# A change to a kernel

A Trainium2 kernel in raw Bass. Each change is traced through the code before it is run; then its result is given, and at the end why.

## The inputs

From the reference program:

~~~python
kernel_name = 'mk_macaron_d1_jaxref_r4_8deaf8'
~~~

The reference program's inputs, by name, type and shape:

~~~text
L0_attn_h: float32 [2, 2048, 256]
L0_attn_down_w: float32 [64, 256]
L0_attn_up_w: float32 [256, 64]
L0_attn_conv_w: float32 [3, 64, 4]
L0_attn_conv_b: float32 [3, 64]
L0_attn_Wr_w: float32 [3, 64, 64]
L0_attn_Wr_b: float32 [3, 64]
L0_attn_Wi_w: float32 [3, 64, 64]
L0_attn_Wi_b: float32 [3, 64]
L0_attn_log_a: float32 [3, 64]
L0_attn_out_w: float32 [3, 64, 64]
L0_attn_norm_w: float32 [3, 64]
L0_ffn_Wr: float32 [256, 8]
L0_ffn_br: float32 [8]
L0_ffn_ln_g: float32 [256]
L0_ffn_ln_b: float32 [256]
L0_ffn_W1: float32 [8, 256, 1024]
L0_ffn_b1: float32 [8, 1024]
L0_ffn_W2: float32 [8, 1024, 256]
L0_ffn_b2: float32 [8, 256]
~~~

## The kernel

This version passes the check below. Parts that the changes do not touch are left out, as marked.

~~~python
from contextlib import ExitStack, nullcontext
import concourse.bass as bass
from concourse import mybir
ALU = mybir.AluOpType
ACT = mybir.ActivationFunctionType
F32 = mybir.dt.float32
BF16 = mybir.dt.bfloat16
I32 = mybir.dt.int32
AX = mybir.AxisListType
ds = bass.ds
P = 128
# ... lines 12 to 67 stand in the diff
    NT = NB * L // P
    NC = 4
    HC = NC // 2
    TPC = L // NC // P
    CH = L // NC
    KD = D // P
    E = router_w.shape[1]
    F = w1_in.shape[2]
    FC = F // P
    NL, DO = conv_b.shape
    T = NB * L
    NTH = NT // 2
    TH = T // 2
    FFNS = 2
    REGION = T + P
# ... lines 83 to 101 stand in the diff
    TABLES = [(p, s) for p in range(FFNS) for s in range(len(COUNT[p]))]
    EAGER = 4
    LATER = E - EAGER
    W1S = 3
    WE = KD * F
    C_MEAN, C_RS, C_GATE, C_ID = D, D + 1, D + 2, D + 3
# ... lines 108 to 110 left out
    assert NB * DO == P and CH == 512 and FC * D == WE and F == 1024
# ... lines 112 to 115 left out
    routed = [nc.dram_tensor(f"routed_rows{f}", [E * REGION, RW], F32, kind="Internal").ap() for f in range(FFNS)]
    x_mid = nc.dram_tensor("x_middle", [T, D], F32, kind="Internal").ap()
    with ExitStack() as ctx:
        def sb(name, shape, dt=F32):
            return ctx.enter_context(nc.sbuf_tensor(name, shape, dt))
# ... lines 121 to 126 left out
        w1 = [sb(f"w1_{i}", [P, WE]) for i in range(W1S)]
# ... lines 128 to 140 left out
        NV = E * FC + 2 * KD + 5 * NL
        vec = sb("vec", [P, NV])
        V_G, V_B = E * FC, E * FC + KD
        V_CB, V_RB, V_IB, V_LA, V_NW = (E * FC + 2 * KD + i * NL for i in range(5))
# ... lines 145 to 155 left out
        slot_no = sb("slot_no", [P, ENTRIES])
# ... lines 157 to 160 left out
        iota_i = sb("iota_i", [P, ENTRIES + 2 * E + 1], I32)
# ... lines 162 to 200 left out
        dest = sb("dest", [P, NT], I32)
# ... lines 202 to 205 left out
        cnt_i = sb("cnt_i", [P, 2 * NC * E], I32)
        seg_m = sb("seg_m", [P, (NC + 1) * E])
        seg_n = sb("seg_n", [P, NC * E])
        seg_end = sb("seg_end", [P, NC * E])
# ... lines 210 to 217 left out
        SEG = max(max(COUNT[0][0] * 3, COUNT[1][-1], 2 * max(EARLY[1])) * E, LATER * COUNT[0][0])
        beyond_s = sb("beyond", [P, SEG])
        jump_s = sb("jump", [P, SEG])
        slot_e = sb("slot_e", [P, ENTRIES])
        slot_ei = sb("slot_ei", [P, ENTRIES], I32)
        slot_v = sb("slot_v", [P, ENTRIES])
        slot_c = sb("slot_c", [P, ENTRIES])
# ... lines 225 to 237 stand in the diff
        act_t = [sb(f"act_t{s}", [P, F]) for s in range(2)]
        tri_f, ones_f = act_t[0][:, 0:P], act_t[0][:, P:2 * P]
        y_b = [sb(f"y_b{s}", [P, D]) for s in range(2)]
        res = [[sb(f"res{i}_{s}", [P, D]) for s in range(2)] for i in range(2)]
        b_in = [bank[0][:, s * D:(s + 1) * D] for s in range(2)]
        b_hid = [bank[1], bank[2]]
# ... lines 244 to 276 left out
        s_ls = sems("logits", FFNS)
        s_ex = sems("shifted_logits", FFNS)
        s_exd = sems("exponentials", FFNS)
        s_oh = sems("onehot_ready", FFNS)
        s_rk = sems("rank_ready", FFNS)
        s_ds = sems("rows_complete", FFNS)
        s_seen = sems("seen_final", FFNS)
        s_cnt = sems("counts_ready", FFNS)
        s_kept = sems("counts_kept", FFNS)
        s_tab = sem("tables_ready")
        s_sc = [sems("rows_routed0_", HC), sems("rows_routed1_", NC)]
        s_fill = sems("regions_filled", FFNS)
        s_up = sem("up_projected")
        s_add = sem("recurrence_added")
        m_pay = [sems(f"slot_rows{m}_", RING) for m in range(FFNS)]
        m_w = [sems(f"slot_weights{m}_", W1S) for m in range(FFNS)]
        m_xn = sems("slot_normalised", FFNS)
        m_xt = sems("slot_transposed", FFNS)
        m_xk = sems("slot_affine", FFNS)
        m_h = sems("first_product_half", FFNS)
        m_a = sems("activated_by_vector", FFNS)
        m_b = sems("activated_by_scalar", FFNS)
        m_y = sems("expert_out", FFNS)
        m_r = sems("result_ready", FFNS)
        m_yk = [sem(f"product_read{p}") for p in range(FFNS)]
        m_s = [sems(f"result_stored{m}_", RING) for m in range(FFNS)]
# ... lines 303 to 323 left out
        def is_pair(p, i):
            return i in PAIR_AT[p]
        def pairs_before(p, i):
            return sum(at < i for at in PAIR_AT[p])
        def entry(p, i):
            return i - pairs_before(p, i)
# ... lines 330 to 336 stand in the diff
        def slot_of(p, u):
            return next(i for i in range(SLOTS[p]) if u in loads_of(p, i))
        def rows_landed(p, i):
            both = sum(at % RING == i % RING for at in PAIR_AT[p] if at <= i)
            return (i // RING + 1 + both) * 16
        def halves_before(p, i):
# ... lines 343 to 347 left out
        def tables_at(p, s):
            return TABLES.index((p, s)) + 1
        def slots_used(eng, p):
            eng.wait_ge(s_tab, tables_at(p, len(COUNT[p]) - 1))
            return eng.value_load(tab_used[p][0:1, 0:1], min_val=FIXED[p], max_val=SLOTS[p])
# ... lines 353 to 356 left out
        def expert_of(eng, p, i):
            e = entry(p, i)
            return eng.value_load(tab_b[p][0:1, e:e + 1], min_val=0, max_val=(E - 1) * FC)
        def expert_of_half(eng, p, i, h):
            n = half_of(p, i, h)
            return eng.value_load(pair_b[p][0:1, n:n + 1], min_val=0, max_val=(E - 1) * FC)
# ... lines 363 to 365 left out
        def _(sp):
            def second_weights(e):
                sp.dma_start(w2[:, e * WE:(e + 1) * WE].rearrange("p (c d) -> p c d", c=FC),
                             w2_rows[e * F:(e + 1) * F, :].rearrange("(c p) d -> p c d", p=P)).then_inc(s_w, 16)
            def load_parameters():
                n_par = [0]
                def load(dst, src):
# ... lines 373 to 376 left out
                load(vec_rows[0:E * FC, :], b1_in.rearrange("e (c p) -> (e c) p", p=P))
                load(vec_rows[V_G:V_G + KD, :], ln_g.rearrange("(k p) -> k p", p=P))
                load(vec_rows[V_B:V_B + KD, :], ln_b.rearrange("(k p) -> k p", p=P))
                for pos, src in ((V_CB, conv_b), (V_RB, gate_r_b), (V_IB, gate_i_b), (V_LA, log_a), (V_NW, norm_w)):
                    for b in range(NB):
                        load(vec_rows[pos:pos + NL, b * DO:(b + 1) * DO], src)
                for b in range(NB):
                    load(lay_l[b * DO:(b + 1) * DO, :, 0:4], conv_w.rearrange("l c k -> c l k"))
                sp.wait_ge(s_zero, 1)
                nat = rec[:, 0:RAW_D].rearrange("p (m l i) -> p m l i", m=3, l=NL)
                for m, src in enumerate((gate_r_w, gate_i_w, out_w)):
                    for b in range(NB):
                        load(nat[b * DO:(b + 1) * DO, m, :, b * DO:(b + 1) * DO], src.rearrange("l o i -> o l i"))
                load(rec[0:DO, RAW_D:RAW_D + D], down_w)
                upn = rec[:, RAW_D + D:RAW_D + 2 * D].rearrange("p (k b i) -> p k b i", k=KD, b=NB)
                for b in range(NB):
                    load(upn[:, :, b, :], up_w.rearrange("(k p) i -> p k i", p=P))
# ... lines 394 to 401 left out
            def empty_rows(r):
                sp.dma_start(routed[r].rearrange("(e q) w -> q e w", e=E)[0:P, :, :],
                             fill[:, None, :].to_broadcast([P, E, RW])).then_inc(s_fill[r], 16)
            def second_weights_by_use(k):
                eb = sp.value_load(later[0:1, k:k + 1], min_val=EAGER * FC, max_val=(E - 1) * FC)
                sp.dma_start(w2[:, ds(eb * (WE // FC), WE)].rearrange("p (c d) -> p c d", c=FC),
                             w2_rows[ds(eb * (F // FC), F), :].rearrange("(c p) d -> p c d", p=P)).then_inc(s_wl[k], 16)
            def pair_second_weights(p, i):
                k = PAIR_AT[p].index(i)
                eb = expert_of_half(sp, p, i, 1)
                if k:
                    sp.wait_ge(m_y[p], PAIR_AT[p][k - 1] + 1)
                sp.dma_start(w2_b.rearrange("p (c d) -> p c d", c=FC),
                             w2_rows[ds(eb * (F // FC), F), :].rearrange("(c p) d -> p c d", p=P)).then_inc(s_w, 16)
            def slot_rows(p, i):
                if is_pair(p, i):
                    for h in range(2):
                        n = half_of(p, i, h)
                        row = sp.value_load(pair_row[p][0:1, n:n + 1], min_val=0, max_val=E * REGION - HALF)
                        if h == 0 and i >= RING:
                            sp.wait_ge(m_s[p][i % RING], i // RING * 16)
                        sp.dma_start(pay[p][i % RING][h * HALF:(h + 1) * HALF, :], routed[p][ds(row, HALF), :]
# ... lines 424 to 426 left out
                row = sp.value_load(tab_row[p][0:1, e:e + 1], min_val=0, max_val=E * REGION - P)
                if i >= RING:
                    sp.wait_ge(m_s[p][i % RING], i // RING * 16)
                sp.dma_start(pay[p][i % RING][:, :], routed[p][ds(row, P), :]).then_inc(m_pay[p][i % RING], 16)
            def weights(p, u):
                i = slot_of(p, u)
                if is_pair(p, i):
                    eb = expert_of_half(sp, p, i, loads_of(p, i).index(u))
                else:
                    eb = expert_of(sp, p, i)
                if u >= W1S:
                    sp.wait_ge(m_h[p], halves_before(p, slot_of(p, u - W1S)) + 2)
                sp.dma_start(w1[u % W1S][:, :].rearrange("p (k f) -> p k f", k=KD),
                             w1_rows[ds(eb * (D // FC), D), :].rearrange("(k p) f -> p k f", p=P)
                             ).then_inc(m_w[p][u % W1S], 16)
            def next_weights(p, u):
                i = slot_of(p, u)
                if i in FIRST[p]:
                    sp.wait_ge(s_tab, tables_at(p, FIRST[p].index(i)))
                weights(p, u)
            def weights_behind(p, i):
                for u in loads_of(p, i):
                    next_weights(p, u + W1S)
            def next_rows(p, i):
                if i in FIRST[p]:
                    s = FIRST[p].index(i)
# ... lines 453 to 459 left out
            def rows_behind_weights(p, i):
                for f in FIRST[p][1:]:
# ... lines 462 to 464 left out
            def rows_in_turn(p, i):
                if i not in FIRST[p][1:] and i - 1 not in FIRST[p][1:]:
# ... lines 467 to 470 left out
            def first_pass():
                n = SLOTS[0]
                for i in range(n):
                    if i + W1S == FIXED[0]:
                        used = slots_used(sp, 0)
                    if i + W1S < n:
                        with has_tile(sp, used if i + W1S >= FIXED[0] else None, 0, i + W1S):
# ... lines 478 to 480 left out
                    if i + RING - 1 < n:
                        with has_tile(sp, used if i + W1S >= FIXED[0] else None, 0, i + RING - 3):
# ... lines 483 to 488 left out
                    if i == FIRST[0][1]:
                        empty_rows(1)
                    if i in WITH:
                        for j in range(i - RING, i):
                            with has_tile(sp, used if i + W1S >= FIXED[0] else None, 0, j):
                                sp.wait_ge(m_s[0][j % RING], j // RING * 16 + 16)
                        load_x(1, WITH.index(i))
            def between_passes():
                used = slots_used(sp, 0)
                for i in range(RING - 1):
                    next_rows(1, i)
                for u in range(FIXED[0], SLOTS[0] + 1):
                    with sp.If(used == u):
                        for i in range(W1S):
                            last = max(j for j in range(u) if j % W1S == i)
                            sp.wait_ge(m_h[0], halves_before(0, last) + 2)
                            next_weights(1, i)
                        results_stored(0, u)
                load_x(1, NC - 1)
            def last_pass():
                n = SLOTS[1]
                for i in range(FIXED[1] - W1S):
                    weights_behind(1, i)
# ... lines 512 to 515 left out
                for i in range(FIXED[1] - W1S, FIXED[1]):
                    for u in loads_of(1, i):
                        if u > loads_of(1, FIXED[1] - W1S - 1)[-1] + W1S:
# ... lines 519 to 522 left out
                def tail(i):
                    with sp.If(used == i):
                        results_stored(1, i)
                    if i < n:
                        with sp.If(used > i):
                            next_weights(1, loads_of(1, i)[0])
# ... lines 529 to 537 left out
            sp.dma_start(rb_all[:, :], router_b[None, :].to_broadcast([P, E])).then_inc(s_rb, 16)
            load_x(0, 2)
            load_parameters()
            for e in range(N_PAR // 6, EAGER):
# ... lines 542 to 551 left out
            sp.dma_start(b2_all[:, :], b2_in.rearrange("e d -> (e d)")[None, :].to_broadcast([P, E * D])).then_inc(s_b2, 16)
# ... lines 553 to 557 left out
        def _(pool):
# ... lines 559 to 573 left out
            g.iota(rows_t[:, :, C_ID:C_ID + 1].bitcast(I32).rearrange("p t w -> p (t w)"), [[P, NT]], base=0,
                   channel_multiplier=1)
            g.memset(fill[:, 0:C_ID], 0.0)
            g.iota(fill[:, C_ID:C_ID + 1].bitcast(I32), [[0, 1]], base=T, channel_multiplier=1)
# ... lines 578 to 605 left out
            last_token = pool.to_reg(T - 1)
            def store(p, i):
                pool.wait_ge(m_r[p], i + 1)
                g.indirect_dma_start(
                    out=x_out if p else x_mid,
                    out_offset=bass.IndirectOffsetOnAxis(ap=pay[p][i % RING][:, C_ID:C_ID + 1].bitcast(I32), axis=0),
                    in_=res[p][i % 2][:, :], in_offset=None, bounds_check=last_token, oob_is_err=False
                ).then_inc(m_s[p][i % RING], 16)
            def beside(at):
                for k in range(SUB * at, SUB * (at + 1)):
                    for c in range(NC):
                        if k == LN_POW[c]:
                            powers(LN, c)
                        for f, m in ((0, R1), (1, R2)):
                            if k == R_POW[f][c]:
                                powers(m, c)
                            for part in range(NJ // 2):
                                if k == R_SCATTER[f][c][part]:
# ... lines 624 to 626 left out
            def first_pass():
                n = SLOTS[0]
                for i in range(n + 2):
                    if i in FIRST[0][1:]:
# ... lines 631 to 641 left out
            def last_pass():
                n = SLOTS[1]
                for i in range(FIXED[1]):
                    if i in FIRST[1]:
# ... lines 646 to 671 left out
        def _(dve):
# ... lines 673 to 677 left out
            v.tensor_copy(slot_no[:, :], iota_i[:, 0:ENTRIES])
# ... lines 679 to 709 left out
            def wide(c):
# ... lines 711 to 715 left out
                v.tensor_copy(r_a_b[c % 2].rearrange("p (j b n) -> p j b n", b=NB, n=DO),
                              rs[:, :, :, None].to_broadcast([P, TPC, NB, DO])).then_inc(r_si[c % 2], 1)
            def centre_down():
# ... lines 719 to 722 left out
                v.scalar_tensor_tensor(out=raw, in0=mean_d[0:DO, 0:1].to_broadcast([DO, D]), scalar=-1.0 / D, in1=raw,
                                       op0=ALU.mult, op1=ALU.add).then_inc(s_dnc, 1)
            def centre_router():
                dve.wait_ge(s_rt, 16)
                dve.wait_ge(s_wrc, 1)
                v.scalar_tensor_tensor(out=wr_c[:, :].rearrange("p (k w) -> p k w", k=KD)[:, :, 0:E],
                                       in0=bank[3][:, None, 0:E].to_broadcast([P, KD, E]), scalar=-1.0 / D,
# ... lines 730 to 733 left out
            def per_e(a):
                return a[:, None, :].to_broadcast([P, NJ, E])
            def per_j(a):
                return a[:, :, None].to_broadcast([P, NJ, E])
            def choose(f, c):
# ... lines 739 to 748 left out
                if f:
                    v.tensor_tensor(lgr[:, :].rearrange("p (b j e) -> p b j e", b=NB, e=E),
                                    bk[cc][1][:, NJ * E:2 * NJ * E].rearrange("p (j b e) -> p b j e", b=NB, e=E),
                                    rms_i[:, cc * NS:(cc + 1) * NS].rearrange("p (j b) -> p b j", b=NB)[:, :, :, None]
                                    .to_broadcast([P, NB, TPC, E]), ALU.mult)
# ... lines 754 to 788 left out
                v.tensor_reduce(dest_f[:, :], jx(rank), AX.X, ALU.add).then_inc(s_seen[f], 1)
                dve.drain()
                d = dest[:, :].rearrange("p (b c j) -> p b c j", b=NB, c=NC)[:, :, c, :]
                v.tensor_copy(d, dest_f[:, :].rearrange("p (b j) -> p b j", b=NB)).then_inc(s_ds[f], 1)
            def keep_counts(f, c):
                dve.wait_ge(s_cnt[f], c + 1)
# ... lines 795 to 807 stand in the diff
                                           op0=ALU.add, op1=ALU.add)
                    dve.drain()
                    v.tensor_scalar(odd_i, left, float(HALF - 1), None, ALU.add)
                    dve.drain()
                    v.tensor_scalar(odd_i, odd_i, HALF.bit_length() - 1, 1, ALU.logical_shift_right, ALU.bitwise_and)
                    dve.drain()
                    v.tensor_copy(odd, odd_i)
                    dve.drain()
                    v.scalar_tensor_tensor(out=key, in0=odd, scalar=float(2 * E), in1=e_desc[:, :], op0=ALU.mult, op1=ALU.add)
                    dve.drain()
                    v.tensor_tensor(order, key[:, None, :].to_broadcast(sq), key[:, :, None].to_broadcast(sq), ALU.is_gt)
                    dve.drain()
# ... lines 820 to 827 stand in the diff
                    dve.drain()
                    v.tensor_reduce(row, of_row, AX.X, ALU.add)
                    v.tensor_tensor(done[:, :], done[:, :], given, ALU.add)
                    v.tensor_tensor(row_done[:, :], row_done[:, :], given, ALU.add)
                    dve.drain()
                    v.tensor_tensor(of_row, of, seg_cap[:, None, 0:E].to_broadcast(of_all), ALU.mult)
                    dve.drain()
                    v.tensor_reduce(short, of_row, AX.X, ALU.add)
                    dve.drain()
                if part == 2:
                    v.tensor_tensor(of_row, of, e_desc[:, None, :].to_broadcast(of_all), ALU.mult)
# ... lines 839 to 848 stand in the diff
                    for h in range(2):
                        on = slice(h * HALF, (h + 1) * HALF)
                        v.tensor_scalar(pair_off[f][on, :], by_half[on, :, h], part_no[on, 0:1], float(T), ALU.is_gt, ALU.mult)
                    dve.drain()
            def tables(f, s, part):
                n, upto = COUNT[f][s], UPTO[f][s]
                last = s + 1 == len(COUNT[f])
                c0 = 0 if f == 0 else upto
                classes = upto + 1 - c0
# ... lines 858 to 864 stand in the diff
                jp = (jump_l if large else jump_s)[:, 0:n * (m - 1)].rearrange("p (t e) -> p t e", e=m - 1)
                def by_kind(a):
                    return a[:, 0:m].rearrange("p (k e) -> p k e", e=E)
                def for_kinds(a):
                    return a[:, None, :].to_broadcast([P, kinds, E])
                if part == 0:
# ... lines 871 to 876 left out
                    if not last:
                        v.scalar_tensor_tensor(out=seg_x[:, whole], in0=cnt_c[:, upto, :], scalar=-float(P - 1), in1=done[:, :],
# ... lines 879 to 881 left out
                    if left:
                        v.tensor_tensor(seg_x[:, 0:left].rearrange("p (c e) -> p c e", e=E), cnt_c[:, c0:c0 + left // E, :],
                                        done[:, None, :].to_broadcast([P, left // E, E]), ALU.subtract)
                        dve.drain()
                        v.tensor_scalar(seg_x[:, 0:left], seg_x[:, 0:left], 0.0, None, ALU.max)
                    v.scalar_tensor_tensor(out=by_kind(seg_cap), in0=for_kinds(cnt_c[:, upto, :]), scalar=-float(P),
                                           in1=for_kinds(e_base), op0=ALU.add, op1=ALU.add)
                    dve.drain()
                    v.tensor_scalar(cnt_i[:, 0:m], seg_x[:, 0:m], float(P - 1), None, ALU.add)
# ... lines 891 to 896 left out
                    if left and not last:
                        up = seg_m[:, E:E + left].rearrange("p (c e) -> p c e", e=E)
                        v.tensor_tensor(up, up, seg_m[:, None, E + left:2 * E + left].to_broadcast([P, left // E, E]), ALU.min)
                        dve.drain()
                    v.tensor_tensor(seg_n[:, 0:m], seg_m[:, E:E + m], seg_m[:, 0:m], ALU.subtract)
                    v.scalar_tensor_tensor(out=by_kind(seg_row), in0=by_kind(seg_m), scalar=float(P), in1=for_kinds(row_done),
                                           op0=ALU.mult, op1=ALU.add)
                    dve.drain()
                if part == 1:
                    v.tensor_tensor_scan(seg_end[:, 0:m], seg_n[:, 0:m], zero_e[:, 0:m], 0.0, ALU.add, ALU.add)
                    v.tensor_tensor(jump_c[:, 0:m - 1], seg_cap[:, 1:m], seg_cap[:, 0:m - 1], ALU.subtract)
                    dve.drain()
                    v.tensor_tensor(seg_pre[:, 0:m], seg_end[:, 0:m], seg_n[:, 0:m], ALU.subtract)
# ... lines 910 to 916 stand in the diff
                    v.tensor_reduce(slot_e[:, 0:n], bs, AX.X, ALU.add)
                    dve.drain()
                    v.tensor_tensor(jump_v[:, 0:m - 1], seg_val[:, 1:m], seg_val[:, 0:m - 1], ALU.subtract)
                    v.tensor_copy(slot_ei[:, 0:n], slot_e[:, 0:n])
                    v.tensor_scalar(slot_r[:, 0:n], slot_no[:, 0:n], float(P), seg_val[:, 0:1], ALU.mult, ALU.add)
                    dve.drain()
                    v.tensor_scalar(tb, slot_ei[:, 0:n], E - 1, FC.bit_length() - 1, ALU.bitwise_and, ALU.logical_shift_left)
                if part == 2:
                    dve.drain()
                    v.tensor_tensor(jp, bs, jump_v[:, None, 0:m - 1].to_broadcast([P, n, m - 1]), ALU.mult)
                    dve.drain()
                    v.tensor_reduce(slot_v[:, 0:n], jp, AX.X, ALU.add)
                if part == 3:
                    dve.drain()
                    v.tensor_tensor(bs, bs, jump_c[:, None, 0:m - 1].to_broadcast([P, n, m - 1]), ALU.mult)
                    dve.drain()
                    v.tensor_reduce(slot_c[:, 0:n], bs, AX.X, ALU.add)
                    v.tensor_tensor(slot_v[:, 0:n], slot_v[:, 0:n], slot_r[:, 0:n], ALU.add)
                if part == 4:
                    dve.drain()
                    v.scalar_tensor_tensor(out=slot_r[:, 0:n], in0=slot_c[:, 0:n], scalar=seg_cap[:, 0:1], in1=slot_v[:, 0:n],
                                           op0=ALU.add, op1=ALU.min)
                    dve.drain()
                    v.tensor_scalar(rw, slot_r[:, 0:n], 0.0, None, ALU.max)
                    v.tensor_tensor(slot_v[:, 0:n], slot_v[:, 0:n], slot_r[:, 0:n], ALU.subtract)
                    dve.drain()
                    v.tensor_scalar(of, slot_v[:, 0:n], part_no[:, 0:1], float(T), ALU.is_gt, ALU.mult).then_inc(s_tab, 1)
                    dve.drain()
                if part == 5:
                    v.tensor_scalar(seg_end[:, 0:m], seg_end[:, 0:m], float(n), None, ALU.min)
                    v.tensor_scalar(seg_pre[:, 0:m], seg_pre[:, 0:m], float(n), None, ALU.min)
                    dve.drain()
                    v.tensor_tensor(seg_end[:, 0:m], seg_end[:, 0:m], seg_pre[:, 0:m], ALU.subtract)
                    dve.drain()
                    v.tensor_reduce(seg_pre[:, 0:E], seg_end[:, 0:m].rearrange("p (k e) -> p e k", e=E), AX.X, ALU.add)
                    dve.drain()
                    v.scalar_tensor_tensor(out=done[:, :], in0=seg_pre[:, 0:E], scalar=float(P), in1=done[:, :],
# ... lines 954 to 959 left out
            def order_of_use():
                n = COUNT[0][0]
                uses = beyond_s[:, 0:LATER * n].rearrange("p (e t) -> p e t", e=LATER)
                pairs = jump_s[:, 0:LATER * LATER].rearrange("p (e k) -> p e k", e=LATER)
                sq = [P, LATER, LATER]
                v.tensor_copy(slot_e[:, 0:n], tab_b[0][:, 0:n])
                v.tensor_scalar(later_b, slot_no[:, 0:LATER], float(FC), float(EAGER * FC), ALU.mult, ALU.add)
                dve.drain()
                v.tensor_tensor(uses, slot_e[:, None, 0:n].to_broadcast([P, LATER, n]),
                                later_b[:, :, None].to_broadcast([P, LATER, n]), ALU.is_equal)
                dve.drain()
                v.scalar_tensor_tensor(out=uses, in0=uses, scalar=-2.0 * ENTRIES,
                                       in1=slot_no[:, None, 0:n].to_broadcast([P, LATER, n]), op0=ALU.mult, op1=ALU.add)
# ... lines 973 to 978 left out
                v.tensor_tensor(pairs, first_use[:, :, None].to_broadcast(sq), first_use[:, None, :].to_broadcast(sq), ALU.is_gt)
# ... lines 980 to 982 left out
                v.tensor_tensor(pairs, slot_no[:, 0:LATER, None].to_broadcast(sq), use_rank[:, None, :].to_broadcast(sq),
                                ALU.is_equal)
                dve.drain()
                v.tensor_tensor(pairs, pairs, later_b[:, None, :].to_broadcast(sq), ALU.mult)
# ... lines 987 to 1056 left out
            def inverse(l, c):
# ... lines 1058 to 1064 left out
                v.tensor_copy(r_a_b[cc].rearrange("p (g n) -> p g n", n=DO), rms_i[:, one, None].to_broadcast([P, NS, DO])
# ... lines 1066 to 1082 left out
            def beside(at):
                for k in range(SUB * at, SUB * (at + 1)):
                    if k == LAYER_COLUMNS:
                        layer_columns()
                    if k == LOG_SIGMOID:
                        log_sigmoid()
                    for c in range(NC):
                        for part in range(2):
                            if k == LN_MOMENTS[c][part]:
                                moments(LN, c, part)
                            if k == ADD[c][part]:
                                add_recurrence(c, part)
                            for f, m in ((0, R1), (1, R2)):
                                if k == R_MOMENTS[f][c][part]:
                                    moments(m, c, part)
                        if k == LN_WIDE[c]:
                            wide(c)
                        for l in range(NL):
                            if k == RESCALE[l][c]:
                                rescale(l, c)
                            if k == CONVOLVE[l][c]:
                                convolve(l, c)
                            if k == GATE_INPUT[l][c]:
                                gate_input(l, c)
                            if k == SCAN[l][c]:
                                scan(l, c)
                            if k == INVERSE[l][c]:
                                inverse(l, c)
                        for f in range(FFNS):
                            if k == R_CHOOSE[f][c]:
                                choose(f, c)
                            if k == R_PLACE[f][c]:
                                place(f, c)
                            if k == R_KEEP_COUNTS[f][c]:
                                keep_counts(f, c)
                    for f in range(FFNS):
                        for part in range(3):
                            if k == PAIR_PARTS[f][part]:
                                pairs(f, part)
                    for f, s in TABLES:
                        for part in range(6):
                            if k == TABLE_PARTS[f][s][part]:
                                tables(f, s, part)
            def norm(p, i):
# ... lines 1127 to 1132 left out
                token = a[:, C_ID:C_ID + 1].bitcast(I32)
                if is_pair(p, i):
                    n = PAIR_AT[p].index(i)
                    off = pair_off[p][:, n:n + 1]
                else:
                    off = tab_off[p][:, entry(p, i):entry(p, i) + 1]
# ... lines 1139 to 1142 left out
            def activate_pair(p, i):
                experts = [expert_of_half(dve, p, i, h) for h in range(2)]
                dve.wait_ge(m_h[p], halves_before(p, i) + 4)
                for c in range(FC // 2, FC):
                    for h in range(2):
                        lo = h * HALF
                        last = v.tensor_scalar(act_t[i % 2][:, c * P + lo:c * P + lo + HALF],
# ... lines 1150 to 1274 left out
        def _(act):
# ... lines 1276 to 1409 left out
            def begin_stage(p, i):
                beside(2 * (PLACE[p][i] - 1))
                act.wait_ge(s_tab, tables_at(p, FIRST[p].index(i)))
# ... lines 1413 to 1470 left out
        def _(pe):
# ... lines 1472 to 1626 left out
            def first_product(p, i, q):
                half = q // 2
                loads = loads_of(p, i)
                if q == 0:
                    pe.wait_ge(m_xk[p], i + 1)
                    for u in loads:
                        pe.wait_ge(m_w[p][u % W1S], u // W1S * 16 + 16)
# ... lines 1634 to 1684 left out
            def second_expert(p, i):
                if p == 0 and i < LATER:
                    if i == 0:
                        pe.wait_ge(s_w, 16 * EAGER)
# ... lines 1689 to 1696 left out
            def begin_stage(p, i):
# ... lines 1698 to 1701 left out
                else:
                    eb = second_expert(p, i - 1)
                    for q in range(4):
                        if q == 2:
                            pe.wait_ge(s_tab, tables_at(p, FIRST[p].index(i)))
# ... lines 1707 to 1817 left out
~~~

## The check

Each version is built for the chip and then run in the instruction-level simulator with its race detector on. The run must end, and the outputs must be finite and agree with the reference within bounds. A version can fail by a data race, a semaphore race, a deadlock, NaN or inf, wrong values, a read of memory that it has not written, or a refusal by the build. The simulator fills memory that was never written with NaN and refuses most reads of bytes that still belong to an earlier tile.

## Change 1, to the kernel above

~~~diff
--- before.py
+++ after.py
@@ -12,56 +12,55 @@
 LN_EPS = 1e-5
 RMS_EPS = 1e-6
 LOG1P_TERMS = 8
-SUB = 96
-LN_POW = [4128, 5088, 6625, 7968]
-LN_WIDE = [4224, 5185, 6720, 7969]
-LN_LOGITS = [16897, 20832, 26688, 34657]
-LN_KEEP_LOGITS = [4225, 5280, 6627, 8736]
-DOWN = [16896, 20833, 26689, 34658]
-KEEP_DOWN = [4224, 5281, 6628, 8738]
-LN_MOMENTS = [[4032, 4128], [4992, 4993], [6529, 6624], [7682, 7873]]
-LN_TRANSPOSE = [[16320, 16608], [19969, 20640], [26112, 26305], [34273, 34464]]
-LN_KEEP = [[4128, 4129], [5088, 5090], [6624, 6625], [8641, 8643]]
-UP = [[23712, 24000], [31776, 31968], [37728, 37920], [44256, 44544]]
-ADD = [[5953, 5955], [7968, 7972], [9409, 9505], [11041, 11137]]
-SPREAD = [[17088, 20835, 27264, 34659], [19392, 23329, 32160, 38208], [21409, 26304, 34656, 41184]]
-RESCALE = [[4225, 5186, 6817, 8645], [4801, 5856, 8064, 9506], [5376, 6625, 8642, 10273]]
-TAP = [[4320, 5283, 6816, 8739], [4896, 5857, 8064, 9600], [5472, 6626, 8737, 10368]]
-CONVOLVE = [[4320, 5280, 7200, 8736], [4896, 5857, 8066, 9600], [5472, 6627, 8646, 10368]]
-GATES = [[17664, 21408, 29568, 35424], [19968, 23713, 32832, 38688], [22368, 26690, 35136, 41952]]
-TANH = [[4416, 5285, 7488, 8832], [4992, 5859, 8160, 9696], [5664, 6629, 8740, 10464]]
-GATE_INPUT = [[4512, 5377, 7680, 9025], [5088, 6049, 8256, 9888], [5664, 7392, 9024, 10560]]
-ROOT = [[4512, 5473, 7776, 9217], [5089, 6144, 8353, 9984], [5666, 7489, 9216, 10560]]
-SCAN = [[4608, 5568, 7872, 9313], [5184, 6240, 8448, 9985], [5760, 7681, 9216, 10752]]
-PROJECT = [[18816, 22656, 31681, 37633], [20834, 25344, 34272, 40512], [23328, 31008, 37344, 43776]]
-SQUARES = [[4704, 5665, 7969, 9409], [5282, 6432, 8640, 10080], [5856, 7872, 9312, 10944]]
-NORMS = [[19104, 22944, 31777, 37729], [21024, 25728, 34368, 40704], [23520, 31680, 37632, 44064]]
-RMS_ROOT = [[4705, 5667, 7970, 9504], [5284, 6433, 8642, 10176], [5858, 7968, 9408, 11040]]
-INVERSE = [[4800, 5761, 7971, 9504], [5281, 6528, 8640, 10177], [5952, 7874, 9408, 11040]]
-R_POW = [[None, None, 0, 288], [6048, 8160, 9696, 11232]]
-R_CHOOSE = [[None, None, 2, 385], [6144, 8160, 9696, 11328]]
-R_EXP = [[None, None, 193, 480], [6240, 8352, 9888, 11424]]
-R_RANKS = [[None, None, 768, 2112], [25152, 33216, 39552, 45888]]
-R_PLACE = [[None, None, 288, 480], [6336, 8352, 9984, 11424]]
-R_COUNTS = [[None, None, 1344, 2400], [25536, 33888, 40320, 46176]]
-R_KEEP_COUNTS = [[None, None, 384, 576], [6432, 8544, 10080, 11520]]
-R_TURN_LOGITS = [[None, None, None, 1536], [24288, 32256, 38400, 45024]]
-R1_TRANSPOSE = [0, 1056]
-R1_KEEP = [194, 288]
-R1_LOGITS = 1345
-R1_KEEP_LOGITS = 289
-R_MOMENTS = [[[None, None], [None, None], [None, None], [1, 192]], [[5954, 6048], [7970, 8065], [9410, 9601],
-    [11136, 11232]]]
-R_SCATTER = [[[None, None, None, None], [None, None, None, None], [289, 290, 480, 481], [482, 672, 673, 864]],
-    [[6432, 6433, 6434, 6624], [8352, 8544, 8545, 8546], [10080, 10081, 10082, 10272], [11424, 11616, 11617,
-    11808]]]
-TABLE_PARTS = [[[None, None, None, None, None, None], [864, 960, 1056, 1057, 1152, None]], [[6433, 6434, 6626,
-    6721, 6816, 6818], [8545, 8546, 8641, 8643, 8644, 9312], [10081, 10176, 10272, 10274, 10464, 10465], [11808,
-    11904, 12000, 12001, 12096, None]]]
-PAIR_PARTS = [[577, 672, 768], [11521, 11616, 11712]]
-LAYER_COLUMNS = 0
-EXP_LOG_A = 192
-LOG_SIGMOID = 289
+SUB = 24
+LN_POW = [936, 1272, 1705, 2161]
+LN_WIDE = [960, 1297, 1704, 2160]
+LN_LOGITS = [3889, 5161, 6865, 8473]
+LN_KEEP_LOGITS = [985, 1276, 1706, 2162]
+DOWN = [3888, 5162, 6864, 8472]
+KEEP_DOWN = [984, 1278, 1707, 2160]
+LN_MOMENTS = [[936, 937], [1272, 1273], [1680, 1681], [2064, 2115]]
+LN_TRANSPOSE = [[3792, 3840], [5089, 5113], [6672, 6720], [8304, 8424]]
+LN_KEEP = [[936, 960], [1273, 1275], [1657, 1704], [2088, 2112]]
+UP = [[5568, 5664], [7057, 7104], [9528, 9600], [11112, 11184]]
+ADD = [[1395, 1417], [1776, 1800], [2380, 2401], [2784, 2786]]
+SPREAD = [[3912, 5163, 6912, 8688], [4464, 5736, 8064, 9504], [4968, 6480, 8880, 10344]]
+RESCALE = [[984, 1299, 1730, 2209], [1105, 1440, 2016, 2377], [1248, 1632, 2210, 2592]]
+TAP = [[986, 1320, 1752, 2232], [1128, 1440, 2016, 2379], [1229, 1656, 2233, 2592]]
+CONVOLVE = [[985, 1300, 1752, 2211], [1128, 1442, 2040, 2378], [1250, 1656, 2256, 2594]]
+GATES = [[4056, 5328, 7056, 9048], [4608, 5832, 8256, 9552], [5016, 6673, 9144, 10488]]
+TANH = [[1032, 1322, 1755, 2280], [1152, 1464, 2064, 2381], [1273, 1658, 2281, 2640]]
+GATE_INPUT = [[1032, 1344, 1778, 2280], [1176, 1489, 2114, 2425], [1272, 1705, 2304, 2688]]
+ROOT = [[1056, 1368, 1920, 2328], [1176, 1512, 2161, 2448], [1344, 1705, 2329, 2712]]
+SCAN = [[1056, 1392, 1824, 2328], [1200, 1560, 2117, 2520], [1368, 1729, 2352, 2736]]
+PROJECT = [[4368, 5664, 7392, 9432], [4896, 6336, 8616, 10224], [5521, 6960, 9481, 11040]]
+SQUARES = [[1080, 1416, 1921, 2376], [1224, 1608, 2163, 2544], [1370, 1753, 2378, 2760]]
+NORMS = [[4416, 5712, 7440, 9480], [4920, 6384, 8689, 10272], [5545, 7008, 9505, 11088]]
+RMS_ROOT = [[1104, 1417, 1922, 2377], [1226, 1609, 2164, 2568], [1371, 1754, 2380, 2761]]
+INVERSE = [[1104, 1417, 1969, 2376], [1226, 1608, 2208, 2570], [1393, 1753, 2379, 2760]]
+R_POW = [[None, None, 0, 48], [1464, 1848, 2424, 2808]]
+R_CHOOSE = [[None, None, 3, 96], [1464, 1968, 2448, 2832]]
+R_EXP = [[None, None, 49, 120], [1512, 1992, 2472, 2856]]
+R_RANKS = [[None, None, 216, 552], [6000, 7944, 9936, 11472]]
+R_PLACE = [[None, None, 48, 144], [1488, 2017, 2472, 2856]]
+R_COUNTS = [[None, None, 288, 696], [6096, 8160, 10008, 11544]]
+R_KEEP_COUNTS = [[None, None, 73, 168], [1513, 2065, 2496, 2880]]
+R1_TRANSPOSE = [0, 48]
+R1_KEEP = [0, 24]
+R1_LOGITS = 192
+R1_KEEP_LOGITS = 48
+R_TURN_LOGITS = [[None, None, None, 217], [5760, 7368, 9696, 11256]]
+R_MOMENTS = [[[None, None], [None, None], [None, None], [0, 1]], [[1416, 1440], [1777, 1825], [2400, 2424], [2785,
+    2808]]]
+R_SCATTER = [[[None, None, None, None], [None, None, None, None], [72, 96, 120, 144], [192, 216, 240, 264]],
+    [[1512, 1560, 1608, 1656], [2040, 2088, 2136, 2160], [2472, 2520, 2568, 2616], [2856, 2904, 2952, 3000]]]
+TABLE_PARTS = [[[None, None, None, None, None, None], [192, 216, 240, 264, 288, None]], [[1536, 1561, 1585, 1634,
+    1635, 1680], [2066, 2088, 2112, 2113, 2116, 2281], [2497, 2544, 2568, 2569, 2593, 2616], [2928, 2929, 2952,
+    2953, 2976, None]]]
+LAYER_COLUMNS = 2
+EXP_LOG_A = 25
+LOG_SIGMOID = 72
+PAIR_PARTS = [[168, 168, 169], [2880, 2904, 2905]]
 def macaron_block(nc, h, down_w, up_w, conv_w, conv_b, gate_r_w, gate_r_b, gate_i_w, gate_i_b, log_a, out_w, norm_w,
                   router_w, router_b, ln_g, ln_b, w1_in, b1_in, w2_in, b2_in, out):
     NB, L, D = h.shape
@@ -83,19 +82,17 @@
     PART = E * (P - 1)
     FULL = -(-(TH - PART) // P)
     HALF = P // 2
-    PAIRS = 3
-    HALVES = 2 * PAIRS
-    PAIRED = HALVES * HALF
-    EARLY = ((FULL - 2,), (6, 8, 8))
+    PAIRS = (1, 3)
+    EARLY = ((FULL - 1,), (4, 9, 9))
     UPTO = ((1, NC - 1), tuple(range(NC)))
     FIRST = [[sum(e[:s]) for s in range(len(e) + 1)] for e in EARLY]
     TAKEN = (P * EARLY[0][0], T - T // NC - PART)
-    LAST = [(T - t + E * (HALF - 1)) // P for t in TAKEN]
+    LAST = [PAIRS[p] + (T - t + E * (P - 1) - 2 * PAIRS[p] * HALF) // P for p, t in enumerate(TAKEN)]
     FIXED = (NT, NT)
-    SLOTS = [FIRST[p][-1] + PAIRS + LAST[p] for p in range(FFNS)]
-    COUNT = [list(e) + [LAST[p]] for p, e in enumerate(EARLY)]
-    PAIR_AT = [[FIRST[p][-1] + 2 + 3 * k for k in range(PAIRS)] for p in range(FFNS)]
-    WITH = (EARLY[0][0] + PAIRS + E, PAIRS + (TH + PART - PAIRED) // P, PAIRS + (T - T // NC + PART - PAIRED) // P)
+    SLOTS = [FIRST[p][-1] + LAST[p] for p in range(FFNS)]
+    COUNT = [list(e) + [LAST[p] - PAIRS[p]] for p, e in enumerate(EARLY)]
+    PAIR_AT = [[FIRST[0][-1] + k for k in (4,)], [FIRST[1][-1] + k for k in (2, 5, 8)]]
+    WITH = (EARLY[0][0] + PAIRS[0] + E - 1, (TH + PART) // P, (T - T // NC + PART) // P)
     PLACE = [[i + sum(b <= i for b in FIRST[0][1:]) for i in range(SLOTS[0])]]
     PLACE.append([PLACE[0][-1] + 1 + i + sum(b <= i for b in FIRST[1]) for i in range(SLOTS[1])])
     ENTRIES = max(map(max, COUNT))
@@ -225,13 +222,13 @@
         slot_r = sb("slot_r", [P, ENTRIES])
         first_use, use_rank, later_f, later_b = slot_c[:, 0:LATER], slot_r[:, 0:LATER], slot_v[:, 0:LATER], jump_v[:, 0:LATER]
         later = sb("later", [P, LATER], I32)
-        tab_row = [sb(f"tab_row{p}", [P, SLOTS[p] - PAIRS], I32) for p in range(FFNS)]
-        tab_b = [sb(f"tab_b{p}", [P, SLOTS[p] - PAIRS], I32) for p in range(FFNS)]
-        tab_off = [sb(f"tab_off{p}", [P, SLOTS[p] - PAIRS], I32) for p in range(FFNS)]
-        pair_tab = sb("pair_tab", [P, FFNS * (2 * HALVES + PAIRS)], I32)
-        pair_row, pair_b, pair_off = ([pair_tab[:, o + p * n:o + (p + 1) * n] for p in range(FFNS)]
-                                      for o, n in ((0, HALVES), (FFNS * HALVES, HALVES), (2 * FFNS * HALVES, PAIRS)))
-        tab_used = [sb(f"tab_used{p}", [P, 1], I32) for p in range(FFNS)]
+        WORDS = [[sum(COUNT[p])] * 3 + [2 * PAIRS[p]] * 2 + [PAIRS[p], 1] for p in range(FFNS)]
+        tab = sb("tab", [P, sum(map(sum, WORDS))], I32)
+        def words(p, n):
+            at = sum(map(sum, WORDS[:p])) + sum(WORDS[p][:n])
+            return tab[:, at:at + WORDS[p][n]]
+        tab_row, tab_b, tab_off, pair_row, pair_b, pair_off, tab_used = (
+            [words(p, n) for p in range(FFNS)] for n in range(7))
         pay = [[sb(f"pay{i}_{s}", [P, RW]) for s in range(RING)] for i in range(2)]
         mn = [[sb(f"mn{i}_{s}", [P, D]) for s in range(2)] for i in range(2)]
         mn_t = [[sb(f"mn_t{i}_{s}", [P, D]) for s in range(2)] for i in range(2)]
@@ -330,7 +327,7 @@
         def half_of(p, i, h):
             return 2 * PAIR_AT[p].index(i) + h
         def pair_weights_landed(p, i):
-            return (EAGER + p * PAIRS + PAIR_AT[p].index(i) + 1) * 16
+            return (EAGER + p * PAIRS[0] + PAIR_AT[p].index(i) + 1) * 16
         def loads_of(p, i):
             u = i + pairs_before(p, i)
             return [u, u + 1] if is_pair(p, i) else [u]
@@ -795,13 +792,14 @@
                 v.tensor_copy(cnt_c[:, c, :], bk[c % 2][0][:, 2 * NJ * E:2 * NJ * E + E]).then_inc(s_kept[f], 1)
                 dve.drain()
             def pairs(f, part):
+                n = 2 * PAIRS[f]
                 every = cnt_c[:, NC - 1, :]
                 left, odd_i, odd, key, place_of, given = (a[:, 0:E] for a in (seg_x, cnt_i, seg_n, seg_val, seg_pre, seg_end))
                 order = beyond_s[:, 0:E * E].rearrange("p (e k) -> p e k", e=E)
-                of = jump_s[:, 0:HALVES * E].rearrange("p (h e) -> p h e", e=E)
-                of_row = beyond_s[:, E * E:E * E + HALVES * E].rearrange("p (h e) -> p h e", e=E)
-                row, short, by = (a[:, 0:HALVES] for a in (slot_v, slot_c, slot_r))
-                sq, of_all = [P, E, E], [P, HALVES, E]
+                of = jump_s[:, 0:n * E].rearrange("p (h e) -> p h e", e=E)
+                of_row = beyond_s[:, E * E:E * E + n * E].rearrange("p (h e) -> p h e", e=E)
+                row, short, by = (a[:, 0:n] for a in (slot_v, slot_c, slot_r))
+                sq, of_all = [P, E, E], [P, n, E]
                 if part == 0:
                     v.tensor_tensor(left, every, done[:, :], ALU.subtract)
                     v.scalar_tensor_tensor(out=seg_cap[:, 0:E], in0=every, scalar=-float(HALF), in1=e_base[:, :],
@@ -820,8 +818,8 @@
                     v.tensor_reduce(place_of, order, AX.X, ALU.add)
                     dve.drain()
                 if part == 1:
-                    v.tensor_scalar(given, place_of, float(HALVES), float(HALF), ALU.is_lt, ALU.mult)
-                    v.tensor_tensor(of, slot_no[:, 0:HALVES, None].to_broadcast(of_all),
+                    v.tensor_scalar(given, place_of, float(n), float(HALF), ALU.is_lt, ALU.mult)
+                    v.tensor_tensor(of, slot_no[:, 0:n, None].to_broadcast(of_all),
                                     place_of[:, None, :].to_broadcast(of_all), ALU.is_equal)
                     dve.drain()
                     v.tensor_tensor(of_row, of, row_done[:, None, :].to_broadcast(of_all), ALU.mult)
@@ -839,10 +837,10 @@
                     v.tensor_tensor(by, row, short, ALU.min)
                     dve.drain()
                     v.tensor_reduce(short, of_row, AX.X, ALU.add)
-                    v.tensor_scalar(pair_row[f][:, :], by, 0.0, None, ALU.max)
+                    v.tensor_scalar(pair_row[f], by, 0.0, None, ALU.max)
                     v.tensor_tensor(row, row, by, ALU.subtract)
                     dve.drain()
-                    v.tensor_scalar(pair_b[f][:, :], short, -float(FC), float(E * FC), ALU.mult, ALU.add)
+                    v.tensor_scalar(pair_b[f], short, -float(FC), float(E * FC), ALU.mult, ALU.add)
                     by_half = row.rearrange("p (k h) -> p k h", h=2)
                     v.tensor_scalar(by_half[:, :, 1], by_half[:, :, 1], float(HALF), None, ALU.add)
                     dve.drain()
@@ -858,7 +856,7 @@
                 kinds = classes + (1 if f and not last else 0)
                 m = kinds * E
                 i0 = FIRST[f][s]
-                slots = i0 + PAIRS if last else i0
+                slots = i0 + PAIRS[f] if last else i0
                 rw, tb, of = (t[f][:, i0:i0 + n] for t in (tab_row, tab_b, tab_off))
                 large = m * n > SEG
                 bs = (beyond_l if large else beyond_s)[:, 0:n * (m - 1)].rearrange("p (t e) -> p t e", e=m - 1)
@@ -910,7 +908,7 @@
                     v.tensor_tensor(bs, slot_no[:, 0:n, None].to_broadcast([P, n, m - 1]),
                                     seg_end[:, None, 0:m - 1].to_broadcast([P, n, m - 1]), ALU.is_ge)
                     if last:
-                        v.tensor_scalar(tab_used[f][:, :], seg_end[:, m - 1:m], float(slots), None, ALU.add)
+                        v.tensor_scalar(tab_used[f], seg_end[:, m - 1:m], float(slots), None, ALU.add)
                     dve.drain()
                     v.scalar_tensor_tensor(out=seg_val[:, 0:m], in0=seg_pre[:, 0:m], scalar=-float(P), in1=seg_row[:, 0:m],
                                            op0=ALU.mult, op1=ALU.add)
~~~

### Trace

1. Hunks in order.
 - The position lists are renumbered from `SUB = 96` to `SUB = 24`.
 - `PAIRS` becomes `(1, 3)`, `EARLY` becomes `((FULL - 1,), (4, 9, 9))`, and `LAST`, `SLOTS`, `COUNT`, `PAIR_AT` and `WITH` follow.
 - The separate `tab_*` tensors and `pair_tab` become one `tab`, cut by `words`.
 - `pair_weights_landed` counts with `PAIRS[0]`.
 - `pairs` takes `n = 2 * PAIRS[f]`.
 - Three writes drop `[:, :]`.
 - `slots` adds `PAIRS[f]`.

2. Sizes. `CH == 512` gives L = 2048. The asserts and numbers fit NB = 2, T = 4096, TH = 2048 and NT = 32. E is taken as 8. PART = 1016 and FULL = 9.
 - Before: EARLY[0] = 7, COUNT = [7,28] and [6,8,8,19], SLOTS = 38 and 44.
 - After: EARLY[0] = 8 and TAKEN = 1024, 2056.
 - LAST[0] = 1 + 3960//128 = 31 and LAST[1] = 3 + 2672//128 = 23.
 - SLOTS = 39 and 45, COUNT = [8,30] and [4,9,9,20], ENTRIES = 30.
 - PAIR_AT = [12] and [24,27,30].

3. Can the last stage need more entries than it has? One half of 64 goes to each of 2 or 6 distinct experts, because `place_of` is a rank. An expert with r rows left needs ceil(max(r-64,0)/128) slots, never above (r-64+127)/128. An expert given nothing needs at most (r+127)/128. The sum is at most floor((3072-128+1016)/128) = 30 for pass 0 and floor((2040-384+1016)/128) = 20 for pass 1. Both equal COUNT. The old bound used HALF-1, and the new one covers pairs that serve fewer experts.

4. Does pass 1 really take 2056 rows early? If stage 2 exhausts the full slots, 3072-1016 = 2056 are taken. If not, its nine are full (1152). If stage 1 exhausted, 1032+1152 suffices. If not, 1152+1152 does. Nothing empty is taken: at least 1024/128 = 8 slots exist for 4, at least 12 for 9, and at least 11 for 9.

5. WITH = (16, 23, 31). Is chunk 0 stored by slot 16? Its slots number at most floor((1024+1016)/128) = 15. Eight are early, unless the cap by full counts leaves some partial. Eight leftovers would need at most 7 full slots in total, yet at least 9 exist, so at most 7 remain. Slots 8..15 without pair 12 hold exactly 7. For 2048 rows: 8 + 1 + floor((1024-128+1016)/128) = 23. For 3072: 8 + 1 + 22 = 31. All match, and pair 12 lies before 16.

6. `tab`. Words of pass 0: 38·3+2+2+1+1 = 120. Pass 1: 42·3+6+6+3+1 = 142. `words` sums the preceding widths, so the slices are disjoint. The order (row, b, off, pair_row, pair_b, pair_off, used) matches the list. Readers such as `tab_used[p][0:1, 0:1]` and `tab_b[p][0:1, e:e + 1]` index a slice, as `pair_row` already did. The last entry index is 38-1-0 = 37 < 38 in pass 0 and 44-3 = 41 < 42 in pass 1. Writers are `tables` (SLOTS-PAIRS words in all) and `pairs`, under the same names. I32 outputs on VectorE are as before.

7. Scratch. SEG = max(24,20,18)·8 = 192. Pass 0 stage 0 is m = 16, n = 8, so 128. Pass 1 stages are 16·4, 16·9 = 144 and 8·20 = 160, all small. `of_row` ends at 64+48 = 112. Pass 0 last is 32·30, which takes `beyond_l`, needing 930 words against 868. Its definition is left out. SBUF growth elsewhere is some hundred bytes, and no total can be formed.

8. s_w. Four eager loads, then one pair load in pass 0, then three. Pass 0 waits (4+0+0+1)·16 = 80, and pass 1 waits 96, 112, 128. These agree with the +16 of each `pair_second_weights`. `m_y` names the preceding pair of the same pass, for p=1 only when k > 0. The callers are left out.

9. Table order on VectorE. `beside` runs keep_counts, then pairs, then tables for equal k. Pass 0: place 144, keep 168, pairs 168,168,169, tables 192..288. Index 288/24 = 12 precedes the stage at 2·(PLACE-1) = 16. Pass 1: PLACE of 0, 4, 13, 22 is 41, 46, 56, 66, so the stages begin at 80, 90, 110, 130. Part 4 falls at 1635/24 = 68, 2116/24 = 88, 2593/24 = 108 and 2976/24 = 124, all before. Part 5 at 1680, 2281 and 2616 precedes the next part 0 or pairs at 2066, 2497 and 2880. `done`, `seg_end` and `seg_pre` are therefore finished when `pairs` aliases them.

10. Does the shorter first stage of pass 1 trap SP? `for i in range(RING - 1): next_rows(1, i)` would meet FIRST[1][1] = 4 if RING were 6 or more, asking for table (1,1), ready at index 88, before the slot 0 weights. RING stands in left-out lines, so this stays open.

11. Cross-engine positions. PE counts four steps per index. LN_TRANSPOSE chunk 1: 212, 213 against LN_KEEP index 53 (212..215), so both lie in that range. Ranks against place: 331 against 84·4 = 336, and 478 against 476. The old lists have 478 against 476 too. CONVOLVE layer 0 chunk 1 sits at 54 and TAP at 55, both inside one slot.

12. The odd one is layer 0, chunk 2: SCAN 1824/24 = 76, PROJECT 308, NORMS 310 (77.5), but ROOT and SQUARES 1920, 1921 at index 80. If SCAN needs ROOT and NORMS needs SQUARES, VectorE at 76 and PE at 308 wait for ScalarE at 80. ScalarE must first pass indices 78, 79, place 39, slot 38. A cycle closes only if the late slots really run, since slot 38 needs a first product after PE 308. Slots from 32 on are conditional through `tab_used`. Typical use is near 36 (8 early, one pair, about 27 entries), so those places would be empty and ScalarE would reach 80 freely. Layer 1 chunk 2 has SCAN 88 and ROOT 90, the stage place, where what ScalarE needs from PE, the first product of slot 3 among it, is issued before PROJECT at 359. The bodies are left out, so no cycle is established.

13. Weighing. Counts, bounds, slices and semaphore totals agree. The risks are the late ROOT and SQUARES of step 12 and RING in step 10, both hangs if real, followed by `beyond_l`. The riskiest new access is the read of `tab_used` inside the shared `tab`, closed by `slots_used` waiting `tables_at(p, len(COUNT[p]) - 1)`. The forecast is a pass, with deadlock as the main alternative.

Verdict before the run: it passes the check (chance of passing: 72 in 100).

### Result

The version failed with a data race.

~~~text
RaceCondition: Single-core race (core 0)
WRITE(w1_0) without proper synchronization with prior op READ(w1_0) which is PE instruction #1216, but this WRITE is only synchronized with PE instructions through #1159. The current op is SDMA packets on HWDGE queue of SP (qSPDynamicHW) engines 0,1,2,3,4,5,6,7,8,9,10,11,12,13,14,15 (#132 on engine 0).
Prior Instruction I-19787 :  PE Matmult wait:S[activated_by_scalar0]>=36 out=[dt.float32@bank1_set:[[512, 128], [1, 128]]] in=[dt.float32@mn_t0_1_set:[[256, 128], [1, 128]], dt.float32@w1_0_set:[[2048, 128], [1, 128]]] start_tensor_calc=True stop_tensor_calc=False tile_size=(128, 128) tile_position=(0, 0) 
Current Instruction I-1890 :  SP DMACopy out=[dt.float32@w1_0_set:[[2048, 128], [1024, 2], [1, 1024]], R64[SP_bcreg0_lo:SP_bcreg0_hi]] in=[dt.float32@in_L0_ffn_W1_set:R[SP_tmp_1888][[1024, 128], [131072, 2], [1, 1024]], R64[SP_bcreg0_lo:SP_bcreg0_hi]] queue=qSPDynamicHW mode=Copy oob_is_err=True cce_op=AluOpType.bypass single_packet=False ant_dge_precooked=True  update:S[slot_weights1_0]+=16
~~~

## Trying a fix

The message sets SP's DMA into `w1_0` (`slot_weights1_0`, pass 1) against PE's read #1216 beside `mn_t0_1`, an odd slot of pass 0. PE is synchronised only through #1159. `weights` puts load u in `w1[u % W1S]`, and past all pairs slot j has load j + PAIRS. `between_passes` picks `last` by `j % W1S == i`, hence by slot. Three pairs shift by W1S = 3, so both agreed; `PAIRS = (1, 3)` shifts pass 0 by one. With `used` at 36, likely here, buffer 0 was last read by slot 35 (load 36), but the wait names slot 33. Pass 0's last reader must be chosen by its load. `weights` and `weights_behind` already do so, and `tail` uses `loads_of`. Restoring three pairs would undo the change.

~~~diff
--- before.py
+++ after.py
@@ -498,5 +498,5 @@
                     with sp.If(used == u):
                         for i in range(W1S):
-                            last = max(j for j in range(u) if j % W1S == i)
+                            last = max(j for j in range(u) if any(w % W1S == i for w in loads_of(0, j)))
                             sp.wait_ge(m_h[0], halves_before(0, last) + 2)
                             next_weights(1, i)
~~~

For every `u` from 32 on, the last three slots are no pairs and hold one load each in distinct buffers, so `halves_before(0, last) + 2` now covers each buffer's last read. The three waits name the same three slots as before in another order, and their rows and weights are already issued, so no new cycle arises. The remaining risk is a second fault in pass 1: RING in step 10 or a late position in step 12. A pass is more likely. Chance of passing: 77 in 100.

The patched version passed the check.

The run confirms that the reordered choice of `last` removes the race and that no later fault stopped this simulator run; the patched version was not run on a chip. The patch cures the fault: each buffer now waits for its own last read. It adds no wait and gives up no part of the change. The forecast's "already issued" rests partly on left-out lines of `first_pass`. The printed lines show no other place to mend.

## Why change 1 failed

Before a buffer is refilled, the issuing engine must have waited for the last read of the load that the buffer held, and `loads_of` fixes that slot by load number. Three extra loads, a multiple of `W1S`, hid the slot test; one extra load does not. A chip could go wrong too: the Trainium skill's architecture page calls unsynchronized access to the same memory a real hazard, and here a DMA can replace weights that a matmul still needs.

The trace in hindsight. Step 10 read the `next_rows(1, i)` loop of `between_passes`, but no step visited the `m_h[0]` wait below it. Step 8 recounted only `s_w`; the first-product buffers, indexed by load, were never retraced with one extra load instead of three. Step 13's claim that "Counts, bounds, slices and semaphore totals agree" left that wait out. It also placed the riskiest access in `tab` and named deadlock as the main alternative to a pass.

The printed lines sufficed. Trying the three residues of `used` shows that the wait for one buffer, number `used % W1S`, always names slot `used` - 3 while its last reader is slot `used` - 1. Only where `used` is a multiple of 3 is that buffer the first one refilled. At the other two residues SP has already waited for slot `used` - 1 on behalf of an earlier buffer, and its program order covers the later DMA. The race on `w1_0` fits `used` at 36, whose last slot, 35, is odd.

The hangs feared in steps 10 and 12 lie in lines that the repair leaves alone. The patched version has the same `RING`, `ROOT` and `SQUARES` and passed, so neither stopped that simulator run; the `beyond_l` doubt of step 7 did not surface there either.

To carry over. When the number of double-load slots changes, recheck every wait that picks a buffer's last reader by slot number, because slot and load agree modulo the buffer count only if the extra loads are a multiple of it.
